# A change to a kernel

A Trainium2 kernel in raw Bass. Each change is traced through the code before it is run; then its result is given, and at the end why.

## The inputs

From the reference program:

~~~python
kernel_name = 'mk_vit_tower_d1_tok_img1024_r4_f1b3a9'
~~~

The reference program's inputs, by name, type and shape:

~~~text
x: float32 [32, 3, 96, 96]
L0_tok_W: float32 [256, 768]
L0_tok_b: float32 [256]
L0_tok_class_token: float32 [1, 1, 256]
L0_tok_pos_embedding: float32 [1, 37, 256]
L0_attn_ln1_w: float32 [256]
L0_attn_ln1_b: float32 [256]
L0_attn_q_w: float32 [256, 256]
L0_attn_q_b: float32 [256]
L0_attn_k_w: float32 [256, 256]
L0_attn_k_b: float32 [256]
L0_attn_v_w: float32 [256, 256]
L0_attn_v_b: float32 [256]
L0_attn_o_w: float32 [256, 256]
L0_attn_o_b: float32 [256]
L0_attn_ln2_w: float32 [256]
L0_attn_ln2_b: float32 [256]
L0_attn_fc_w: float32 [1024, 256]
L0_attn_fc_b: float32 [1024]
L0_attn_proj_w: float32 [256, 1024]
L0_attn_proj_b: float32 [256]
L0_ffn_gate_w: float32 [16, 256]
L0_ffn_Wg: float32 [16, 1024, 256]
L0_ffn_Wu: float32 [16, 1024, 256]
L0_ffn_Wd: float32 [16, 256, 1024]
L0_ffn_Sg: float32 [512, 256]
L0_ffn_Su: float32 [512, 256]
L0_ffn_Sd: float32 [256, 512]
~~~

## The kernel

This version passes the check below. Parts that the changes do not touch are left out, as marked.

~~~python
from contextlib import ExitStack
import numpy as np
import concourse.bass as bass
from concourse import mybir
P = 128
IMAGES, GRID, PATCH_K = 32, 36, 768
SEQ = GRID + 1
T = IMAGES * SEQ
TILES = -(-T // P)
TP = TILES * P
D = 256
KC = D // P
TKC = PATCH_K // P
H, HD = 16, 16
HH = H // 2
MLP = 1024
MC = MLP // P
# ... lines 18 to 23 stand in the diff
BASE = SEQ + 2
BITS = 30
ROUNDS = BITS // 2
# ... lines 27 to 40 left out
K_ID, K_TRI = 0, P
# ... lines 42 to 45 left out
KCOLS = K_IOTA + HC
# ... lines 47 to 50 left out
U32 = mybir.dt.uint32
# ... lines 52 to 54 left out
class Step:
    def __init__(self, i, c):
        self.i, self.c, self.par = i, c, c % 2
    @property
    def n(self):
        return self.i * 2 + self.c
    @property
    def half(self):
        return self.i + self.c // 2
    def off(self, k):
        return Step(self.i, self.c + k)
    def times(self, per, plus):
        return self.i * (2 * per) + (self.c * per + plus)
def vit_tower(nc, patches, sel, wtok, base, wqkv, bias, wo, wfc, wproj, cols, gate,
              wsh, wsd, wex, consts, out):
    with ExitStack() as ctx:
        def sb(name, shape, dt=F32):
            return ctx.enter_context(nc.sbuf_tensor(name, shape, dt))
        def sem(name):
            return ctx.enter_context(nc.semaphore(name))
# ... lines 75 to 81 stand in the diff
            return bank[(3, 2)[j % 2]] if j < EARLY else bank[(3, 2, 5, 6)[j % 4]]
        ps_sd = [bank[b][:, h * D:(h + 1) * D] for b in (4, 7, 5, 6) for h in range(2)]
        ps_gate, ps_up, ps_down = (bank[2], bank[5]), (bank[3], bank[6]), (bank[4], bank[7])
        ps_xt, ps_ot = bank[0], bank[1]
        rows = nc.dram_tensor("token_rows", (TP, ROW), F32).ap()
        parts = nc.dram_tensor("bias_parts", (len(PARTS), BIASES), BF16).ap()
        kst = sb("kst", [P, KCOLS])
        ident = kst[:, K_ID:K_ID + P]
# ... lines 90 to 128 left out
        hsh_s = sb("hsh_s", [P, TP])
# ... lines 130 to 136 left out
        yT = sb("yT", [P, KC, TP])
# ... lines 138 to 152 left out
        iota_b = sb("iota_b", [P, HC], BF16)
        cgt = sb("cgt", [P, E])
        late16, n_hot, n_dig = late[:].bitcast(BF16), TILES * 2 * HC, TILES * E * 4
        onehot = [late16[:, b * n_hot:(b + 1) * n_hot].rearrange("p (t e c) -> p t e c", e=2, c=HC) for b in range(2)]
        digits = late16[:, 2 * n_hot:2 * n_hot + n_dig].rearrange("p (t e k) -> p t e k", e=E, k=4)
        slotf = sb("slotf", [HC, E, 4])
        warm = sb("warm", [1, 2])
        slot = sb("slot", [HC, E, 2], U32)
        gel_sh = sb("gel_sh", [P, 512])
        flat3 = lambda t: t[:].rearrange("p k n -> p (k n)")
        hshT = [flat3(wtok_s)[:, 0:TP], flat3(wqkv_s)[:, 0:TP], wex_s[1][:, WGU:WGU + TP], hsh_s[:]]
        as16 = lambda t: flat3(t).bitcast(F16)
        n16 = WGU // HALVES
        def w16(par, part, piece):
            if par == 0:
                return as16((wfc_s, wproj_s)[part])[:, piece * n16:(piece + 1) * n16]
            if part == 0:
                return as16(wsh_s)[:, piece * n16:(piece + 1) * n16]
# ... lines 171 to 180 stand in the diff
            taken += n
            assert taken <= SCRATCH
            return scratch[:, taken - n:taken]
        xgT = [part(KC * C).rearrange("p (k c) -> p k c", k=KC) for _ in range(2)]
        x16 = [[part(KC * C // 2).bitcast(F16).rearrange("p (k c) -> p k c", k=KC) for _ in range(2)] for _ in range(2)]
# ... lines 186 to 192 stand in the diff
        dn_in = [sem(f"dn_in{b}") for b in range(2)]
# ... lines 194 to 199 stand in the diff
        a_stats, a_shift, a_rstd, x0_made, xh_made = sem("a_stats"), sem("a_shift"), sem("a_rstd"), sem("x0_made"), sem("xh_made")
        xh_turned, xnT_made = sem("xh_turned"), sem("xnT_made")
        qk_done, v_done, neg_made, exp_made, v_made = sem("qk_done"), sem("v_done"), sem("neg_made"), sem("exp_made"), sem("v_made")
        qk_made = sem("qk_made")
        prod_made, num_done = sem("prod_made"), sem("num_done")
        attnT_made, o_done = sem("attnT_made"), sem("o_done")
        x1_made, c_stats, c_rstd, x2_made = sem("x1_made"), sem("c_stats"), sem("c_rstd"), sem("x2_made")
        x2_turned, x2T_made = sem("x2_turned"), sem("x2T_made")
        fc_done, hid_made = sem("fc_done"), sem("hid_made")
        proj_done, hx_made, h2_made = sem("proj_done"), sem("hx_made"), sem("h2_made")
        f_stats, f_rstd, y_made = sem("f_stats"), sem("f_rstd"), sem("y_made")
        y_turned, yT_made = sem("y_turned"), sem("yT_made")
        v_passed, a_passed, p_passed = sem("v_passed"), sem("a_passed"), sem("p_passed")
        v_chain, p_chain = sem("v_chain"), sem("p_chain")
        logits_done, centred, exps_made, scores_made = sem("logits_done"), sem("centred"), sem("exps_made"), sem("scores_made")
        cmp_made, counted = sem("cmp_made"), sem("counted")
        split_made, prefixed = sem("split_made"), sem("prefixed")
        digits_made, hot_made, slots_done, slots_made = sem("digits_made"), sem("hot_made"), sem("slots_done"), sem("slots_made")
        sgu_done, sgel_made, shid_made = sem("sgu_done"), sem("sgel_made"), sem("shid_made")
        sd_done, init_made = sem("sd_done"), sem("init_made")
        slot_copied = sem("slot_copied")
        row_in = [sem(f"row_in{b}") for b in range(2)]
        whi_made, wlo_made = sem("whi_made"), sem("wlo_made")
        xhi_made, xlo_made = sem("xhi_made"), sem("xlo_made")
        x_turned, xgT_made = sem("x_turned"), sem("xgT_made")
        egu_done, egel_made, ehid_made = sem("egu_done"), sem("egel_made"), sem("ehid_made")
        down_done, eoT_made, e_turned, eo_made = sem("down_done"), sem("eoT_made"), sem("e_turned"), sem("eo_made")
        scattered, weight_made = sem("scattered"), sem("weight_made")
        FOUND_LATE = 5
        BESIDE_PAIR = (range(0, 3), range(3, 6), range(6, 8), ())
        block = ctx.enter_context(nc.Block())
        SPAN = 2 * P
# ... lines 232 to 238 stand in the diff
        QUOTA = 4
        BESIDE = [max(0, min(QUOTA, STEPS - BEFORE - r * QUOTA)) or QUOTA for r in range(ROUNDS)]
        HIDE = {r: [j for j in range(EARLY, len(SHARED)) if max(1, -(-(4 * (j - EARLY + 1) - BEFORE) // QUOTA)) == r]
                for r in range(ROUNDS)}
        @block.sync
        def _(sp):
            def load_patch(s):
                sp.dma_start(patch_s[s.par][:], patches[s.n]).then_inc(patch_in[s.par], 16)
                sp.dma_start(sel_s[s.par][:], sel[s.n]).then_inc(patch_in[s.par], 16)
            sp.dma_start(wtok_s[:], wtok).then_inc(w_in["tok"], 16)
            load_patch(Step(0, 0))
            sp.dma_start(base_s[:], base).then_inc(w_in["tok"], 16)
            sp.wait_ge(bias_made, 5)
            sp.dma_start(parts.rearrange("n (p j) -> p n j", p=P), bpart[:]).then_inc(bias_out, 16)
            load_patch(Step(0, 1))
            sp.wait_ge(ones_made, 1)
            sp.wait_ge(bias_out, 16)
            for n, q in enumerate(PARTS):
                sp.dma_start(bias_s[q:q + 1, :], parts[n:n + 1, :]).then_inc(bias_in, 16)
            sp.dma_start(wo_s[:], wo).then_inc(w_in["o"], 16)
            sp.dma_start(wfc_s[:], wfc).then_inc(w_in["fc"], 16)
            sp.dma_start(wproj_s[:], wproj).then_inc(w_in["proj"], 16)
            def load_gu(s, e):
                sp.dma_start(wex_s[s.par][:, 0:WGU], wex[e, :, 0:WGU]).then_inc(gu_in[s.par], 16)
            def load_dn(s, e):
                sp.dma_start(wex_s[s.par][:, WGU:WEX], wex[e, :, WGU:WEX]).then_inc(dn_in[s.par], 16)
            def store_y(s):
                sp.wait_ge(y_made, s.times(1, 1))
                sp.dma_start(rows[bass.ds(s.n * P, P), 0:D], y_s[s.par][:]).then_inc(y_out[s.par], 16)
            def next_patch(s):
                sp.wait_ge(tok_done, s.times(1, -1))
                load_patch(s)
            next_patch(Step(0, 2))
            sp.dma_start(gate_s[:], gate).then_inc(w_in["moe"], 16)
            sp.dma_start(wsh_s[:], wsh).then_inc(w_in["moe"], 16)
            sp.dma_start(wsd_s[:], wsd).then_inc(w_in["moe"], 16)
            next_patch(Step(0, 3))
            next_patch(Step(0, 4))
# ... lines 277 to 288 stand in the diff
            sp.wait_ge(sd_done, TILES)
            load_dn(Step(0, 1), 1)
            for t in range(0, TILES, 2):
                sp.wait_ge(init_made, t + 2)
                sp.dma_start(out[t * P:(t + 2) * P, :].rearrange("(t p) d -> p t d", p=P), h_all[:, t:t + 2, :]).then_inc(init_out, 16)
            def next_gu(s):
                sp.wait_ge(wlo_made, s.times(HALVES, -HALVES))
                load_gu(s, s.n)
            def next_dn(s):
                sp.wait_ge(down_done, s.times(1, -1))
                load_dn(s, s.n)
            next_gu(Step(0, 2))
            with sp.Fori(0, E // 2 - 2) as i:
# ... lines 302 to 308 left out
        def _(gp):
            gp.memset(bias_s[:], 0.0)
            gp.memset(nhalf[:], -0.5)
            gp.memset(minus[:], -1.0)
# ... lines 313 to 318 stand in the diff
                gp.wait_ge(p_chain, base_count(1))
                return gp.tensor_tensor(rstd[:, k:k + 1], tmp[:, k:k + 1], nhalf[:], ALU.pow)
            def shift_of(k, at):
# ... lines 322 to 325 left out
            def norm_c(s, at):
                gp.wait_ge(c_stats, s.times(1, 1))
                gp.wait_ge(x2_made, s.times(1, 0))
                inverse_root(1, mv[:, 1, 1:2], at).then_inc(p_chain, 1)
                shift_of(1, at).then_inc(c_rstd, 1)
            def norm_a(s, at):
                gp.wait_ge(a_stats, s.times(1, 1))
                gp.wait_ge(xh_made, s.times(1, 0))
                inverse_root(0, mv[:, 0, 1:2], at).then_inc(p_chain, 1)
                shift_of(0, at).then_inc(a_shift, 1)
                gp.tensor_tensor(tmp[:, 4:5], rstd[:, 0:1], rstd[:, 0:1], ALU.mult).then_inc(p_chain, 1)
                gp.wait_ge(p_chain, at(4))
                gp.tensor_tensor(tmp[:, 5:6], tmp[:, 4:5], mv[:, 0, 1:2], ALU.mult).then_inc(p_chain, 1)
                gp.wait_ge(p_chain, at(5))
                inverse_root(3, tmp[:, 5:6], lambda k: at(5 + k)).then_inc(a_rstd, 1)
            def norm_f(s, at):
                gp.wait_ge(f_stats, s.times(1, 1))
                gp.wait_ge(y_made, s.times(1, 0))
                inverse_root(2, mv[:, 2, 1:2], at).then_inc(p_chain, 1)
                shift_of(2, at).then_inc(f_rstd, 1)
            def sum_hx(s):
# ... lines 347 to 371 stand in the diff
                    gp.wait_ge(x_turned, s.times(1, -1))
                    gp.wait_ge(weight_made, s.times(2, -2))
                for k in range(2):
                    b = 2 * s.par + k
                    gp.sem_inc(p_passed, 1)
                    gp.indirect_dma_start(xg[b][:], None, rows, bass.IndirectOffsetOnAxis(slot_g[b][:], 0))\
                      .then_inc(row_in[s.par], 16)
            def scatter(s, k):
                b = 2 * s.par + k
                gp.wait_ge(eo_made, s.times(2, 1 + k))
                if not (isinstance(s.n, int) and s.n == 0):
                    gp.wait_ge(scattered, s.times(32, 0))
                gp.sem_inc(p_passed, 1)
# ... lines 385 to 394 stand in the diff
            gather(Step(0, 0), True)
            gather(Step(0, 1), True)
            gather(Step(0, 2), False)
            gp.wait_ge(init_out, 16 * TILES // 2)
            turn_rows(Step(0, 1), False)
            with gp.Fori(0, E // 2 - 2) as i:
# ... lines 401 to 406 left out
        def _(act):
# ... lines 408 to 415 left out
            def copy_h(s):
                act.wait_ge(tok_done, s.times(1, 1))
                act.activation(h_all[:, s.n, :], ps_tok[:, 0:D], ACT.Copy).then_inc(h_copied, 1)
# ... lines 419 to 421 left out
            def norm_a(s):
                act.wait_ge(a_shift, s.times(1, 1))
                norm(x_all[:, s.n, :], h_all[:, s.n, :], 0, x0_made)
            def norm_c(s):
                act.wait_ge(c_rstd, s.times(1, 1))
                norm(x2[s.par][:], x_all[:, s.n, :], 1, x2_made)
            def norm_f(s, has_older=True):
                act.wait_ge(f_rstd, s.times(1, 1))
                if has_older:
                    act.wait_ge(y_out[s.par], s.half * 16)
                norm(y_s[s.par][:], h_all[:, s.n, :], 2, y_made)
            def scale_xh(s):
                act.wait_ge(a_rstd, s.times(1, 1))
                act.wait_ge(x0_made, s.times(1, 1))
                act.sem_inc(a_passed, 1)
                act.activation(xh[s.par][:], x_all[:, s.n, :], ACT.Copy, scale=rstd[:, 3:4]).then_inc(xh_made, 1)
# ... lines 438 to 442 left out
            def turn_xn(s):
                act.wait_ge(xh_turned, s.times(1, 1))
                affine(xnT, ps_xn, COL_LN1W, COL_LN1B).then_inc(xnT_made, 1)
            def negate_qk(s):
                act.wait_ge(qk_done, s.times(1, 1))
                act.wait_ge(qk_made, s.times(1, 0))
# ... lines 449 to 455 left out
            def turn_attn(s):
                act.wait_ge(num_done, s.times(2, 2))
                act.activation(attnT[:].rearrange("p k t -> p (k t)"), ps_at, ACT.Copy).then_inc(attnT_made, 1)
            def turn_x2(s):
                act.wait_ge(x2_turned, s.times(1, 1))
                affine(x2T, ps_tr, COL_LN2W, COL_LN2B).then_inc(x2T_made, 1)
            def gelu(s):
                for g in range(2):
                    act.wait_ge(fc_done, s.times(2, g + 1))
                    for k in range(4):
                        m = 4 * g + k
                        last = act.activation(hidT[:, m, :], ps_fc[g][:, k * P:(k + 1) * P], ACT.Gelu,
                                              bias=colc[:, COL_FCB + m:COL_FCB + m + 1])
                    last.then_inc(hid_made, 1)
            def turn_y(s):
                act.wait_ge(y_turned, s.times(1, 1))
                act.activation(yT[:, :, bass.ds(s.n * P, P)], ps_y.rearrange("p (k t) -> p k t", k=KC),
                               ACT.Copy).then_inc(yT_made, 1)
            act.wait_ge(w_in["consts"], 32)
            copy_h(Step(0, 0))
            norm_a(Step(0, 0))
            scale_xh(Step(0, 0))
            copy_h(Step(0, 1))
            turn_xn(Step(0, 0))
# ... lines 480 to 482 left out
            norm_a(Step(0, 1))
            scale_xh(Step(0, 1))
            turn_xn(Step(0, 1))
            def gelu_shared(j):
                act.wait_ge(sgu_done, j + 1)
                if j >= 2:
                    act.wait_ge(shid_made, j - 1)
# ... lines 490 to 552 stand in the diff
            act.activation(score[:], score[:], ACT.Exp).then_inc(exps_made, 1)
            def split_w(s, pieces):
                for n in pieces:
# ... lines 556 to 560 left out
            for j in range(EARLY, len(SHARED)):
                gelu_shared(j)
                if j - EARLY < HALVES:
                    split_w(Step(0, 0), (j - EARLY,))
# ... lines 565 to 592 left out
            with act.Fori(0, E // 2 - 1) as i:
# ... lines 594 to 598 left out
        def _(ve):
# ... lines 600 to 612 left out
            ve.tensor_copy(iota_b[:], kst[:, K_IOTA:K_IOTA + HC]).then_inc(v_passed, 1)
# ... lines 614 to 630 left out
            def normalise(s, at):
                ve.wait_ge(v_chain, at)
                ve.tensor_tensor(qkt[:], qkt[:], rden[:].unsqueeze(2).to_broadcast([P, H, H]), ALU.mult).then_inc(v_chain, 1)
# ... lines 634 to 639 left out
            def a_moments(s, at):
                ve.wait_ge(h_copied, s.times(1, 1))
                ve.wait_ge(a_rstd, s.times(1, 0))
                moments(0, h_all[:, s.n, :], at, a_stats)
            def c_moments(s, at):
                ve.wait_ge(o_done, s.times(1, 1))
                ve.wait_ge(x0_made, s.times(1, 1))
                ve.tensor_tensor(x_all[:, s.n, :], ps_o[:, 0:D], x_all[:, s.n, :], ALU.add).then_inc(x1_made, 1)
                ve.wait_ge(x1_made, s.times(1, 1))
                ve.wait_ge(c_rstd, s.times(1, 0))
                moments(1, x_all[:, s.n, :], at, c_stats)
            def f_moments(s, at):
                ve.wait_ge(proj_done, s.times(1, 1))
                ve.wait_ge(hx_made, s.times(1, 1))
                ve.tensor_tensor(h_all[:, s.n, :], ps_proj[:, 0:D], hx[:], ALU.add).then_inc(h2_made, 1)
                ve.wait_ge(h2_made, s.times(1, 1))
                ve.wait_ge(f_rstd, s.times(1, 0))
                moments(2, h_all[:, s.n, :], at, f_stats)
            def combine(s):
                ve.wait_ge(exp_made, s.times(1, 1))
                ve.scalar_tensor_tensor(qk[s.par][:], ps_qk[:], 0.0, expo[:], ALU.max, ALU.add).then_inc(qk_made, 1)
# ... lines 661 to 734 stand in the diff
                ins.then_inc(v_chain, 1)
                ve.wait_ge(v_chain, chain)
            lg = ps_logit[:, 0:TILES * E].rearrange("p (t e) -> p t e", e=E)
# ... lines 738 to 765 left out
            for r in range(ROUNDS):
# ... lines 767 to 769 left out
                if r:
                    chain += 1
                    ve.tensor_tensor(cand[:], cand[:], gain2[:], ALU.bitwise_or).then_inc(v_chain, 1)
                if bit:
                    link(ve.tensor_scalar(step3[:], step3[:], 2, None, ALU.logical_shift_right))
                    chain += 1
                    ve.tensor_tensor(next3[:], step3[:], cand[:].unsqueeze(1).to_broadcast([P, 3, E]), ALU.bitwise_or)\
                      .then_inc(v_chain, 1)
                for j in HIDE[r]:
                    shared_hidden(j)
# ... lines 780 to 790 left out
            for k, op in enumerate((ALU.is_gt, ALU.is_equal)):
# ... lines 792 to 802 left out
            link(ve.tensor_scalar(gef[:, 1], pos[:], float(HC) - 0.5, None, ALU.is_gt))
            link(ve.tensor_scalar(gef[:, 0], pos[:], float(HC) - 0.5, None, ALU.is_lt))
            for k, col in enumerate((K_CHUNK, K_PART)):
# ... lines 806 to 809 left out
            link(ve.scalar_tensor_tensor(flat(pos_b[:]), flat(gef[:, 1]), -float(HC), flat(pos[:]), ALU.mult, ALU.add))
            iota = iota_b[:].unsqueeze(1).unsqueeze(1).to_broadcast([P, TILES, 2, HC])
            def hot(q):
                if q >= 2:
                    ve.wait_ge(slots_done, q - 1)
                a = pos_b[:, :, 2 * q:2 * q + 2].unsqueeze(3).to_broadcast([P, TILES, 2, HC])
                ve.tensor_tensor(onehot[q % 2], a, iota, ALU.is_equal).then_inc(hot_made, 1)
            def tokens(q):
                ve.wait_ge(slots_done, q + 1)
                f = slotf[:, 2 * q:2 * q + 2, :]
                ve.tensor_copy(f.rearrange("p e k -> p (e k)"), ps_slot[0:HC, 8 * q:8 * q + 8]).then_inc(slots_made, 1)
                ve.wait_ge(slots_made, q + 1)
# ... lines 822 to 831 stand in the diff
            shared_out(1)
            hot(2)
            tokens(1)
# ... lines 835 to 846 left out
                                        1 / SPLIT ** 2, gel[p % 2], ALU.mult, ALU.mult).then_inc(ehid_made, 1)
            def take_weight(s):
                if not (isinstance(s.n, int) and s.n < 2):
# ... lines 850 to 865 stand in the diff
                take_weight(s)
                if not last:
                    copy_slot(s.off(2))
                for p in range(PAIRS):
# ... lines 870 to 872 left out
                    if p == 2 and nxt:
                        split_x(s.off(1))
                    if nxt:
# ... lines 876 to 882 left out
            with ve.Fori(0, (E - 3 - FOUND_LATE) // 2) as i:
# ... lines 884 to 890 left out
        def _(pe):
            def turn_two(dst, src, done):
                for k in range(KC):
                    last = pe.transpose(dst[:, k * P:(k + 1) * P], src[:, k * P:(k + 1) * P], ident)
# ... lines 895 to 897 left out
            def embed(s, part=None):
                cut = TKC // 2
                if part != 1:
                    pe.wait_ge(patch_in[s.par], s.half * 32 + 32)
                    if not (isinstance(s.n, int) and s.n == 0):
                        pe.wait_ge(h_copied, s.times(1, 0))
                    pe.matmul(ps_tok[:, 0:D], sel_s[s.par][:], base_s[:], start=True, stop=False)
                for k in range(cut if part == 1 else 0, cut if part == 0 else TKC):
                    last = pe.matmul(ps_tok[:, 0:D], patch_s[s.par][:, k, :], wtok_s[:, k, :], start=False, stop=(k == TKC - 1))
                if part != 0:
                    last.then_inc(tok_done, 1)
            def turn_xh(s):
                pe.wait_ge(xh_made, s.times(1, 1))
                if not (isinstance(s.n, int) and s.n == 0):
                    pe.wait_ge(v_made, s.times(1, 0))
                turn_two(ps_xn, xh[s.par], xh_turned)
            def project_qk(s):
                if not (isinstance(s.n, int) and s.n == 0):
                    pe.wait_ge(qk_made, s.times(1, 0))
# ... lines 917 to 926 left out
            def project_attn(s):
                pe.wait_ge(attnT_made, s.times(1, 1))
                if not (isinstance(s.n, int) and s.n == 0):
                    pe.wait_ge(x1_made, s.times(1, 0))
                add_bias(ps_o, B_O, D)
                for k in range(KC):
                    last = pe.matmul(ps_o[:, 0:D], attnT[:, k, :], wo_s[:, k, :], start=False, stop=(k == KC - 1))
                last.then_inc(o_done, 1)
            def turn_x2(s):
                pe.wait_ge(x2_made, s.times(1, 1))
                turn_two(ps_tr, x2[s.par], x2_turned)
            def mlp(s):
                pe.wait_ge(x2T_made, s.times(1, 1))
                for m in range(MC):
                    for k in range(KC):
                        last = pe.matmul(ps_fc[m // 4][:, (m % 4) * P:(m % 4 + 1) * P], wfc_s[:, k, m * P:(m + 1) * P],
                                         x2T[:, k, :], start=(k == 0), stop=(k == KC - 1))
                    if m % 4 == 3:
                        last.then_inc(fc_done, 1)
# ... lines 946 to 952 stand in the diff
                        pe.wait_ge(hid_made, s.times(2, m // 4 + 1))
                    last = pe.matmul(ps_proj[:, 0:D], hidT[:, m, :], wproj_s[:, m, :], start=False, stop=(m == MC - 1))
                last.then_inc(proj_done, 1)
            def turn_y(s):
# ... lines 957 to 963 stand in the diff
                        last = pe.matmul(ps_at[:, g * P:(g + 1) * P], prod_v[g][:, j * P:(j + 1) * P], ident,
                                         is_transpose=True, start=(j == 0), stop=(j == H - 1))
                    last.then_inc(num_done, 1)
            def shared_gate_up(j):
# ... lines 968 to 970 left out
                if j == 1:
                    pe.wait_ge(qk_made, TILES)
# ... lines 973 to 987 left out
            def early(*blocks):
                for j in blocks:
                    for _ in shared_gate_up(j):
                        pass
            def keep_busy(n):
                for _ in range(n):
# ... lines 994 to 997 left out
            embed(Step(0, 0))
            embed(Step(0, 1))
            pe.wait_ge(w_in["consts"], 32)
            keep_busy(4)
            turn_xh(Step(0, 0))
            keep_busy(4)
            pe.wait_ge(bias_in, 16 * len(PARTS))
            pe.wait_ge(w_in["qkv"], 16)
            project_v(Step(0, 0))
            project_qk(Step(0, 0))
# ... lines 1008 to 1063 stand in the diff
            pe.wait_ge(yT_made, TILES)
            logits(TILES - 1).then_inc(logits_done, 1)
            def shared_down(t):
# ... lines 1067 to 1076 left out
            def chain_of(parts):
                for part in parts:
                    yield from part
            filler = chain_of([shared_gate_up(j) for j in range(EARLY, len(SHARED))] + [shared_down(t) for t in range(TILES)])
            def fill(n):
                for _ in range(n):
# ... lines 1083 to 1104 left out
            def slots(q):
# ... lines 1106 to 1108 left out
                for e in (2 * q, 2 * q + 1):
                    for t in range(TILES):
                        last = pe.matmul(ps_slot[0:HC, 4 * e:4 * e + 4], onehot[q % 2][:, t, e % 2, :], digits[:, t, e, :],
# ... lines 1112 to 1114 left out
            assert left >= 12
# ... lines 1116 to 1121 left out
            slots(2)
            def turn_x(s):
                pe.wait_ge(row_in[s.par], s.half * 32 + 32)
# ... lines 1125 to 1131 stand in the diff
            fill(4)
            def gate_up(s, p):
                if p == 0:
                    pe.wait_ge(wlo_made, s.times(HALVES, HALVES))
                    pe.wait_ge(xlo_made, s.times(1, 1))
                if not (isinstance(s.n, int) and s.n == 0 and p < 2):
                    pe.wait_ge(ehid_made, s.times(PAIRS, p - 1))
                for w, dst in ((0, ps_gate), (KC, ps_up)):
                    for x in range(2):
                        m = 2 * p + x
                        products = [(k, a, b) for k in range(KC) for a, b in ((0, 0), (0, 1), (1, 0))]
                        for n, (k, a, b) in enumerate(products):
# ... lines 1144 to 1158 left out
            def turn_eo(s):
                pe.wait_ge(eoT_made, s.times(1, 1))
                if not (isinstance(s.n, int) and s.n == 0):
                    pe.wait_ge(eo_made, s.times(2, 0))
                for b in range(2):
                    for k in range(KC):
                        last = pe.transpose(ps_ot[0:HC, b * D + k * P:b * D + (k + 1) * P], eoT[:, k, b * HC:(b + 1) * HC], ident)
# ... lines 1166 to 1190 left out
            with pe.Fori(0, (E - 1 - FOUND_LATE) // 2) as i:
# ... lines 1192 to 1196 left out
def _lay_out(inp):
    f = {k: np.asarray(v) for k, v in inp.items()}
    def chunks(w):
        return np.ascontiguousarray(w.T.reshape(-1, P, w.shape[0]).transpose(1, 0, 2))
    x = f["x"].reshape(IMAGES, 3, 6, 16, 6, 16).transpose(0, 2, 4, 1, 3, 5).reshape(IMAGES, GRID, PATCH_K)
    tok = np.zeros((TP, PATCH_K), x.dtype)
    tok[:T].reshape(IMAGES, SEQ, PATCH_K)[:, 1:] = x
    a = {"patches": np.ascontiguousarray(tok.reshape(TILES, P, TKC, P).transpose(0, 3, 2, 1))}
    sel = np.zeros((BASE, TP), np.float32)
    t = np.arange(T)
# ... lines 1207 to 1210 left out
    a["base"] = np.concatenate([f["L0_tok_pos_embedding"][0], f["L0_tok_b"][None], f["L0_tok_class_token"][0]])
# ... lines 1212 to 1218 left out
    two = lambda v: v.reshape(-1, P).T
# ... lines 1220 to 1233 left out
    c[:, K_LIM:K_LIM + TILES * E] = np.where(tt * P + np.arange(P)[:, None] < T, 2.0, -1.0)
    c[:, K_IOTA:] = np.arange(HC)
    a["consts"] = c
    return {k: np.ascontiguousarray(v) for k, v in a.items()}
_ORDER = ["patches", "sel", "wtok", "base", "wqkv", "bias", "wo", "wfc", "wproj", "cols", "gate",
          "wsh", "wsd", "wex", "consts"]
def kernel(**inputs):
# ... lines 1241 to 1246 left out
    args.append(nc.dram_tensor("out_rows", (TP, D), F32, kind="ExternalOutput").ap())
    vit_tower(nc, *args)
    r = _run(nc, [{f"in_{n}": laid[n] for n in _ORDER}], core_ids=[0])
    return r.results[0]["out_rows"][:T].reshape(IMAGES, SEQ, D)
~~~

## The check

Each version is built for the chip and then run in the instruction-level simulator with its race detector on. The run must end, and the outputs must be finite and agree with the reference within bounds. A version can fail by a data race, a semaphore race, a deadlock, NaN or inf, wrong values, a read of memory that it has not written, or a refusal by the build. The simulator fills memory that was never written with NaN and refuses most reads of bytes that still belong to an earlier tile. The race detector takes semaphore waits and drains, with what follows from them, as order. Queue order serves between TensorE's matmuls and transposes, except in the row-tile case below; on another engine it does not order a compute instruction's write after an earlier compute instruction's read, whatever the distance. It also counts as data races, when nothing orders them, two engines on one PSUM bank and 32-partition quadrant, reads included; two matmuls from different row tiles of one tiling mode into one bank and quadrant; and two Pool instructions in which different Q7 cores both read or both write the same 16 partitions, the cores being counted from each operand's start partition. A wait on an engine's compute instruction covers its earlier compute instructions. Most reads of SBUF or PSUM bytes last written under another tensor's name are refused, padding included.

## Change 1, to the kernel above

~~~diff
--- before.py
+++ after.py
@@ -18,6 +18,7 @@
 E = 16
 C = int(T * 2.0 / E)
 HC = C // 2
+HR = -(-HC // 16) * 16
 SH = 512
 SC = SH // P
 ROW = D + E
@@ -75,7 +76,7 @@
         bank = [ctx.enter_context(nc.psum_tensor(f"bank{n}", [P, 512], F32)) for n in range(8)]
         ps_tok, ps_tr, ps_qk, ps_v, ps_o = bank[0], bank[1], bank[2], bank[3], bank[4]
         ps_fc, ps_proj = (bank[5], bank[6]), bank[7]
-        ps_at = bank[0][:, D:2 * D]
+        ps_at = bank[1][:, D:2 * D]
         ps_xn, ps_y = bank[3][:, D:2 * D], bank[7][:, D:2 * D]
         ps_logit, ps_count, ps_prefix, ps_slot = bank[0], bank[1], bank[0], bank[0][:, 320:320 + 4 * E]
         def ps_shared(j):
@@ -171,10 +172,11 @@
             if piece < 6:
                 return as16(wtok_s)[:, piece * n16:(piece + 1) * n16]
             return as16(wqkv_s)[:, (piece - 6) * n16:(piece - 5) * n16]
-        slot_g = [sb(f"slot_g{b}_{k}", [HC, 1], U32) for b in range(2) for k in range(2)]
-        slot_s = [sb(f"slot_s{b}_{k}", [HC, 1], U32) for b in range(2) for k in range(2)]
+        slot_g = [sb(f"slot_g{b}_{k}", [HR, 1], U32) for b in range(2) for k in range(2)]
+        slot_s = [sb(f"slot_s{b}_{k}", [HR, 1], U32) for b in range(2) for k in range(2)]
+        assert T + 2 * (HR - HC) <= TP
         weight = [sb(f"weight{b}_{k}", [HC, 1]) for b in range(2) for k in range(2)]
-        xg = [sb(f"xg{b}_{k}", [HC, ROW]) for b in range(2) for k in range(2)]
+        xg = [sb(f"xg{b}_{k}", [HR, ROW]) for b in range(2) for k in range(2)]
         taken = 0
         def part(n):
             nonlocal taken
@@ -186,7 +188,8 @@
         gel = [part(2 * C) for _ in range(2)]
         hexT = part(MC * C).rearrange("p (m c) -> p m c", m=MC)
         eoT = part(KC * C).rearrange("p (k c) -> p k c", k=KC)
-        eo = [part(D)[0:HC] for _ in range(4)]
+        eo_all = part(4 * D)[0:HR]
+        eo = [eo_all[:, n * D:(n + 1) * D] for n in range(4)]
         w_in = {n: sem(f"in_{n}") for n in ("bias", "consts", "tok", "qkv", "o", "fc", "proj", "moe")}
         patch_in = [sem(f"patch_in{b}") for b in range(2)]
         gu_in = [sem(f"gu_in{b}") for b in range(2)]
@@ -194,6 +197,7 @@
         y_out = [sem(f"y_out{b}") for b in range(2)]
         score_out = sem("score_out")
         init_out = sem("init_out")
+        spare_made, eo_cleared = sem("spare_made"), sem("eo_cleared")
         ones_made, casts_made, bias_made = sem("ones_made"), sem("casts_made"), sem("bias_made")
         bias_out, bias_in = sem("bias_out"), sem("bias_in")
         tok_done, h_copied = sem("tok_done"), sem("h_copied")
@@ -232,7 +236,7 @@
         width = lambda lo: min(SPAN, T - lo)
         rows_of = lambda t: min(P, T - t * P)
         SHARED = [(lo, m) for lo in range(0, TP, SPAN) for m in range(SC)]
-        EARLY = 9
+        EARLY = 8
         REUSE = lambda j: 2 if j < EARLY + 2 else 4
         STEPS = 4 * (len(SHARED) - EARLY)
         BEFORE = 4
@@ -277,12 +281,11 @@
             load_gu(Step(0, 0), 0)
             load_dn(Step(0, 0), 0)
             load_gu(Step(0, 1), 1)
-            with sp.Fori(0, 2) as i:
-                for c in (1, 2):
-                    next_patch(Step(i, c + 4))
-                    store_y(Step(i, c - 1))
-            next_patch(Step(0, TILES - 1))
-            for t in range(4, TILES):
+            for t in range(5, TILES):
+                next_patch(Step(0, t))
+                if t >= 7:
+                    store_y(Step(0, t - 7))
+            for t in range(TILES - 7, TILES):
                 store_y(Step(0, t))
             sp.wait_ge(scores_made, 1)
             sp.dma_start(rows[:, D:ROW].rearrange("(t p) e -> p t e", p=P), score[:]).then_inc(score_out, 16)
@@ -313,6 +316,8 @@
             gp.memset(ones_b[:], 1.0)
             gp.memset(warm[:], 0.0).then_inc(ones_made, 1)
             gp.wait_ge(ones_made, 1)
+            for n, idx in enumerate(slot_g + slot_s):
+                gp.iota(idx[:], [[0, 1]], base=T - HC + (n % 2) * (HR - HC), channel_multiplier=1).then_inc(spare_made, 1)
             def inverse_root(k, var, base_count):
                 gp.sem_inc(p_passed, 1)
                 gp.tensor_scalar(tmp[:, k:k + 1], var, EPS, None, ALU.add).then_inc(p_chain, 1)
@@ -347,25 +352,26 @@
                 gp.wait_ge(x1_made, s.times(1, 1))
                 gp.wait_ge(h2_made, s.times(1, 0))
                 gp.tensor_tensor(hx[:], h_all[:, s.n, :], x_all[:, s.n, :], ALU.add).then_inc(hx_made, 1)
-            for t in range(3):
-                norm_a(Step(0, t), lambda k, t=t: 6 * t + k)
-            def turn(s):
-                at = lambda k: s.times(12, 6 + k)
-                norm_c(s.off(-1), at)
-                sum_hx(s.off(-1))
-                norm_a(s.off(2), lambda k: at(3 + k))
-                norm_f(s.off(-1), lambda k: at(9 + k))
-            with gp.Fori(0, 3) as i:
-                turn(Step(i, 1))
-                turn(Step(i, 2))
-            turn(Step(0, 7))
-            count = 6 + 12 * 8
-            for c in (TILES - 2, TILES - 1, TILES):
-                s = Step(0, c - 1)
-                norm_c(s, lambda k: count + k)
-                sum_hx(s)
-                norm_f(s, lambda k: count + 3 + k)
-                count += 6
+            count = 0
+            def after(n):
+                nonlocal count
+                count += n
+                base = count - n
+                return lambda k: base + k
+            norm_a(Step(0, 0), after(6))
+            norm_a(Step(0, 1), after(6))
+            for t in range(TILES + 1):
+                s = Step(0, t)
+                if t + 2 < TILES:
+                    norm_a(s.off(2), after(6))
+                if t == TILES:
+                    norm_f(s.off(-2), after(3))
+                if t >= 1:
+                    norm_c(s.off(-1), after(3))
+                    sum_hx(s.off(-1))
+                if 2 <= t < TILES:
+                    norm_f(s.off(-2), after(3))
+            norm_f(Step(0, TILES - 1), after(3))
             def gather(s, first):
                 gp.wait_ge(slot_copied, s.times(2, 2))
                 if not first:
@@ -385,10 +391,12 @@
                 gp.indirect_dma_start(out, bass.IndirectOffsetOnAxis(slot_s[b][:], 0), eo[b], None,
                                       compute_op=ALU.add).then_inc(scattered, 16)
             def turn_rows(s, last):
-                scatter(s.off(-1), 0)
                 if not last:
                     gather(s.off(2), False)
-                scatter(s.off(-1), 1)
+                for k in range(2):
+                    scatter(s.off(-1), k)
+            gp.wait_ge(num_done, 2 * TILES)
+            gp.memset(eo_all, 0.0).then_inc(eo_cleared, 1)
             for b in range(2):
                 gp.wait_ge(y_out[b], 16 * TILES // 2)
             gp.wait_ge(score_out, 16)
@@ -490,63 +498,53 @@
                 n = width(SHARED[j][0])
                 act.activation(gel_sh[:, (j % 2) * SPAN:(j % 2) * SPAN + n], ps_shared(j)[:, 0:n],
                                ACT.Gelu).then_inc(sgel_made, 1)
-            def turn(s, older, prev, nxt, third, blocks=()):
-                if nxt:
+            copy_h(Step(0, 2))
+            def turn(t, blocks=()):
+                s = Step(0, t)
+                if t + 1 < TILES:
                     load_exp()
-                if prev:
+                if t >= 1:
                     turn_attn(s.off(-1))
-                if older:
-                    norm_f(s.off(-2), not isinstance(s.n, int) or s.n >= 4)
-                if nxt:
+                if t + 1 < TILES:
                     copy_v(s.off(1))
                     negate_qk(s.off(1))
                     exp_qk(s.off(1))
-                if prev:
-                    norm_c(s.off(-1))
-                if older:
-                    turn_y(s.off(-2))
+                if t + 2 < TILES:
+                    norm_a(s.off(2))
+                    scale_xh(s.off(2))
                 for j in blocks:
                     gelu_shared(j)
-                if prev:
+                if t >= 1:
+                    norm_c(s.off(-1))
                     turn_x2(s.off(-1))
-                if third:
-                    copy_h(s.off(2))
-                if prev:
+                if t + 2 < TILES:
+                    turn_xn(s.off(2))
+                if t >= 3:
+                    turn_y(s.off(-3))
+                if t + 3 < TILES:
+                    copy_h(s.off(3))
+                if t >= 1:
                     gelu(s.off(-1))
-                if third:
-                    norm_a(s.off(2))
-                    scale_xh(s.off(2))
-                    turn_xn(s.off(2))
-            turn(Step(0, 0), False, False, True, True)
-            for c in (1, 2, 3):
-                turn(Step(0, c), c > 1, True, True, True)
-            with act.Fori(0, 2) as i:
-                turn(Step(i, 4), True, True, True, True)
-                turn(Step(i, 5), True, True, True, True)
-            turn(Step(0, 8), True, True, True, False, (0,))
+                if t >= 2:
+                    norm_f(s.off(-2), t >= 4)
+            for t in range(TILES - 2):
+                turn(t)
+            turn(TILES - 2, (0,))
+            turn(TILES - 1, (1, 2))
             s9 = Step(0, TILES - 1)
-            s8 = s9.off(-1)
-            turn_attn(s8)
-            norm_f(s8.off(-1))
-            norm_c(s8)
-            gelu_shared(1)
-            turn_y(s8.off(-1))
-            gelu_shared(2)
-            turn_x2(s8)
-            gelu(s8)
+            turn_attn(s9)
+            norm_f(s9.off(-1))
             gelu_shared(3)
             gelu_shared(4)
-            turn_attn(s9)
-            norm_f(s8)
             norm_c(s9)
-            turn_y(s8)
+            turn_x2(s9)
             gelu_shared(5)
+            turn_y(s9.off(-2))
+            turn_y(s9.off(-1))
+            gelu(s9)
             gelu_shared(6)
-            turn_x2(s9)
+            norm_f(s9)
             gelu_shared(7)
-            gelu(s9)
-            norm_f(s9)
-            gelu_shared(8)
             load_exp()
             turn_y(s9)
             act.wait_ge(centred, 1)
@@ -661,74 +659,61 @@
             a_moments(Step(0, 0), lambda k: k)
             a_moments(Step(0, 1), lambda k: 1 + k)
             combine(Step(0, 0))
-            CHAIN = 10
             def shared_hidden(j):
                 lo, m = SHARED[j]
                 ve.wait_ge(sgel_made, j + 1)
                 n = width(lo)
                 ve.tensor_tensor(hshT[m][:, lo:lo + n], ps_shared(j)[:, SPAN:SPAN + n],
                                  gel_sh[:, (j % 2) * SPAN:(j % 2) * SPAN + n], ALU.mult).then_inc(shid_made, 1)
-            def turn(s, at, prev, nxt, third, blocks=()):
-                n = 0
-                def gain():
-                    nonlocal n
-                    n += 1
-                    return at(n)
-                ve.wait_ge(qk_made, s.times(1, 1))
+            chain = 2
+            def after(n):
+                nonlocal chain
+                chain += n
+                base = chain - n
+                return lambda k: base + k
+            def turn(t, blocks=()):
+                s = Step(0, t)
+                ve.wait_ge(qk_made, t + 1)
                 qk_product(s, 1)
-                product1 = gain()
-                if prev:
-                    c_moments(s.off(-1), lambda k, n=n: at(n + k))
-                    gain()
-                if prev:
-                    ve.wait_ge(num_done, s.times(2, 0))
+                product1 = after(1)(1)
+                if t >= 1:
+                    ve.wait_ge(num_done, 2 * t)
                 qk_product(s, 0)
-                product0 = gain()
+                product0 = after(1)(1)
+                if t + 2 < TILES:
+                    a_moments(s.off(2), after(1))
+                if t >= 2:
+                    f_moments(s.off(-2), after(1))
                 qk_sum(s, 1, product1)
-                gain()
+                after(1)
+                if t >= 1:
+                    c_moments(s.off(-1), after(1))
+                for j in blocks:
+                    shared_hidden(j)
                 qk_sum(s, 0, product0)
-                sum0 = gain()
-                if third:
-                    a_moments(s.off(2), lambda k, n=n: at(n + k))
-                    gain()
+                sum0 = after(1)(1)
                 ve.wait_ge(v_chain, sum0)
                 ve.tensor_reduce(den[:], qkt[:], AX, ALU.add).then_inc(v_chain, 1)
-                summed = gain()
+                summed = after(1)(1)
                 ve.wait_ge(v_chain, summed)
                 ve.reciprocal(rden[:], den[:]).then_inc(v_chain, 1)
-                inverted = gain()
-                normalise(s, inverted)
-                scaled = gain()
+                normalise(s, after(1)(1))
+                scaled = after(1)(1)
                 v_product(s, 0, scaled)
                 v_product(s, 1, scaled)
-                if nxt:
+                if t + 1 < TILES:
                     combine(s.off(1))
-                for j in blocks:
-                    shared_hidden(j)
-                if prev:
-                    f_moments(s.off(-1), lambda k, n=n: at(n + k))
-                    gain()
-                return n
-            chain = 2
-            chain += turn(Step(0, 0), lambda k: 2 + k, False, True, True)
-            assert chain == CHAIN
-            at = lambda s: lambda k: s.times(CHAIN, k)
-            with ve.Fori(0, 3) as i:
-                for c in (1, 2):
-                    turn(Step(i, c), at(Step(i, c)), True, True, True)
-            turn(Step(0, 7), at(Step(0, 7)), True, True, True)
-            chain = CHAIN * 8
-            chain += turn(Step(0, 8), lambda k: CHAIN * 8 + k, True, True, False, (0,))
-            chain += turn(Step(0, 9), lambda k, c=chain: c + k, True, False, False, (1, 2))
+            for t in range(TILES - 1):
+                turn(t)
+            turn(TILES - 1, (0, 1, 2))
             s9 = Step(0, TILES - 1)
-            shared_hidden(3)
-            shared_hidden(4)
-            c_moments(s9, lambda k: chain + k)
-            for j in (5, 6, 7):
+            f_moments(s9.off(-1), after(1))
+            c_moments(s9, after(1))
+            for j in (3, 4, 5):
                 shared_hidden(j)
-            f_moments(s9, lambda k: chain + 1 + k)
-            shared_hidden(8)
-            chain += 2
+            f_moments(s9, after(1))
+            shared_hidden(6)
+            shared_hidden(7)
             def link(ins):
                 nonlocal chain
                 chain += 1
@@ -822,10 +807,12 @@
                 link(ve.scalar_tensor_tensor(slot[:, 2 * q:2 * q + 2, :], f[:, :, 0:2], float(P), f[:, :, 2:4], ALU.mult, ALU.add))
             def copy_slot(s):
                 for k in range(2):
-                    ve.tensor_copy(slot_g[2 * s.par + k][:], slot[:, s.n, k:k + 1]).then_inc(slot_copied, 1)
+                    ve.tensor_copy(slot_g[2 * s.par + k][0:HC], slot[:, s.n, k:k + 1]).then_inc(slot_copied, 1)
             hot(0)
             hot(1)
             tokens(0)
+            ve.wait_ge(spare_made, 8)
+            ve.wait_ge(eo_cleared, 1)
             copy_slot(Step(0, 0))
             copy_slot(Step(0, 1))
             shared_out(0)
@@ -850,16 +837,16 @@
                     ve.wait_ge(eo_made, s.times(2, -2))
                 ve.wait_ge(row_in[s.par], s.half * 32 + 32)
                 for k in range(2):
-                    ve.tensor_copy(weight[2 * s.par + k][:], xg[2 * s.par + k][:, bass.ds(s.n + D, 1)]).then_inc(weight_made, 1)
+                    ve.tensor_copy(weight[2 * s.par + k][:], xg[2 * s.par + k][0:HC, bass.ds(s.n + D, 1)]).then_inc(weight_made, 1)
             def weigh(s):
                 if not (isinstance(s.n, int) and s.n < 2):
                     ve.wait_ge(scattered, s.times(32, -32))
                 for k in range(2):
-                    ve.tensor_copy(slot_s[2 * s.par + k][:], slot[:, s.n, k:k + 1])
+                    ve.tensor_copy(slot_s[2 * s.par + k][0:HC], slot[:, s.n, k:k + 1])
                 ve.wait_ge(e_turned, s.times(1, 1))
                 ve.wait_ge(weight_made, s.times(2, 2))
                 for k in range(2):
-                    ve.tensor_scalar(eo[2 * s.par + k], ps_ot[0:HC, k * D:(k + 1) * D],
+                    ve.tensor_scalar(eo[2 * s.par + k][0:HC], ps_ot[0:HC, k * D:(k + 1) * D],
                                      weight[2 * s.par + k][:], None, ALU.mult).then_inc(eo_made, 1)
             def expert(s, first, last, q=None):
                 nxt = not isinstance(s.n, int) or s.n < E - 1
@@ -946,7 +933,8 @@
             def project_mlp(s):
                 if not (isinstance(s.n, int) and s.n == 0):
                     pe.wait_ge(h2_made, s.times(1, 0))
-                    pe.wait_ge(yT_made, s.times(1, 0))
+                if s.n >= 2:
+                    pe.wait_ge(yT_made, s.n - 1)
                 add_bias(ps_proj, B_PROJ, D)
                 for m in range(MC):
                     if m % 4 == 0:
@@ -957,7 +945,6 @@
                 pe.wait_ge(y_made, s.times(1, 1))
                 turn_two(ps_y, y_s[s.par], y_turned)
             def sum_values(s):
-                pe.wait_ge(h_copied, TILES if isinstance(s.n, int) and s.n > TILES - 3 else s.times(1, 3))
                 for g in range(2):
                     pe.wait_ge(prod_made, s.times(2, g + 1))
                     for j in range(H):
@@ -1008,56 +995,50 @@
             keep_busy(10)
             turn_xh(Step(0, 1))
             keep_busy(4)
-            def turn(s, older, prev, nxt, third, blocks=()):
-                if nxt:
+            embed(Step(0, 2))
+            def turn(t, blocks=()):
+                s = Step(0, t)
+                if t >= 1:
+                    sum_values(s.off(-1))
+                if t + 1 < TILES:
                     project_v(s.off(1))
-                if prev:
+                if t >= 1:
                     project_attn(s.off(-1))
-                if nxt:
+                if t + 1 < TILES:
                     project_qk(s.off(1))
-                if third:
-                    embed(s.off(2), 0)
-                if older:
-                    turn_y(s.off(-2))
+                if t + 3 < TILES:
+                    embed(s.off(3))
                 early(*blocks)
-                if prev:
+                if t >= 1:
                     turn_x2(s.off(-1))
-                if third:
-                    embed(s.off(2), 1)
-                if prev:
+                if t + 2 < TILES:
+                    turn_xh(s.off(2))
+                if t >= 3:
+                    turn_y(s.off(-3))
+                if t >= 1:
                     mlp(s.off(-1))
                     project_mlp(s.off(-1))
-                sum_values(s)
-                if third:
-                    turn_xh(s.off(2))
-            turn(Step(0, 0), False, False, True, True)
+            turn(0)
             pe.wait_ge(w_in["o"], 16)
             pe.wait_ge(w_in["fc"], 16)
             pe.wait_ge(w_in["proj"], 16)
-            turn(Step(0, 1), False, True, True, True)
-            with pe.Fori(0, 3) as i:
-                turn(Step(i, 2), True, True, True, True)
-                turn(Step(i, 3), True, True, True, True)
+            for t in range(1, TILES - 2):
+                turn(t)
             pe.wait_ge(w_in["moe"], 48)
-            turn(Step(0, 8), True, True, True, False, (0,))
+            turn(TILES - 2, (0,))
+            turn(TILES - 1, (1, 2))
             s9 = Step(0, TILES - 1)
-            s8 = s9.off(-1)
-            project_attn(s8)
-            early(1, 2)
-            turn_y(s8.off(-1))
-            turn_x2(s8)
-            mlp(s8)
-            project_mlp(s8)
             sum_values(s9)
+            project_attn(s9)
             early(3, 4)
-            project_attn(s9)
-            turn_y(s8)
-            early(5, 6)
             turn_x2(s9)
-            early(7)
+            early(5)
+            turn_y(s9.off(-2))
+            turn_y(s9.off(-1))
             mlp(s9)
+            pe.wait_ge(yT_made, TILES - 1)
             project_mlp(s9)
-            early(8)
+            early(6, 7)
             for t in range(TILES - 1):
                 logits(t)
             turn_y(s9)
@@ -1125,7 +1106,7 @@
                 for b in range(2):
                     for k in range(KC):
                         last = pe.transpose(ps_xt[:, k * C + b * HC:k * C + (b + 1) * HC],
-                                            xg[2 * s.par + b][:, k * P:(k + 1) * P], ident[0:HC, 0:HC])
+                                            xg[2 * s.par + b][0:HC, k * P:(k + 1) * P], ident[0:HC, 0:HC])
                 last.then_inc(x_turned, 1)
             pe.wait_ge(slots_made, E // 2 - FOUND_LATE)
             turn_x(Step(0, 0))
~~~

### Trace

1. Inventory, in diff order.
   - `HR` is added. HC = 148/2 = 74, so HR = 80.
   - `ps_at` moves from bank 0 to bank 1, columns 256:512.
   - `slot_g`, `slot_s` and `xg` grow to 80 partitions.
   - `eo` becomes four slices of `eo_all`.
   - `spare_made` and `eo_cleared` are new; `EARLY` goes from 9 to 8.
   - SP: patch loads and y stores are unrolled and reordered.
   - Pool: eight `iota`s, a new norm order, gather before scatter, and a memset of `eo_all`.
   - ACT, VE, PE: turns are unrolled. `sum_values(t-1)` opens turn t, f work lags by two tiles and `turn_y` by three; the tails are rewritten.
   - PE waits: `project_mlp` now waits `yT_made` at s.n-1, and `sum_values` loses its `h_copied` wait.
   - VE: `copy_slot`, `weigh` and `take_weight` use rows 0:HC. PE: `turn_x` does too.

2. Indices and space. T = 1184 and TP = 1280, so the assert reads 1184 + 12 <= 1280. The iota base is 1110 for even n and 1116 for odd n, so partitions 74..79 hold 1184..1189 or 1190..1195. These are rows inside `rows` and `out`. `eo_all` takes the same 4*D of scratch as before. The widened tiles add partitions and no bytes per partition. `copy_slot` overwrites rows 0:74 only after `ve.wait_ge(spare_made, 8)`, which orders it behind all eight iotas.

3. Padding of `eo`. The scatter reads 80 rows while `weigh` writes 74. Who writes 74..79? `gp.memset(eo_all, 0.0)` does, and VE waits `eo_cleared`. Adding zeros to spare rows leaves the result alone.

4. `ps_at` in bank 1 beside `ps_tr`. `sum_values(t-1)` writes it and ACT `turn_attn` reads it, raising `attnT_made` to t. `project_attn(t-1)` waits for t before `turn_x2(t-1)` writes bank 1. ACT then reads `ps_tr`, and `mlp` waits `x2T_made` before the next `sum_values`. Both halves alternate under waits. Removing the `h_copied` wait matches `ps_at` leaving bank 0, and `embed` keeps its own.

5. Chain counts on VE. They start at 2. Turn 0 adds product1, product0, a, sum1, sum0, den, rden and normalise, giving 10. Turn 5 adds those eight plus f and c, ten in all. The `after` closures bind their base at the call, so the counts agree with program order. Pool uses 6 for a, 3 for c and 3 for f, in call order; the last trip t=10 runs norm_f(8), norm_c(9), sum_hx(9), and norm_f(9) follows after the loop.

6. Could back-to-back moments collide? In turn t, `a_moments(t+2)` precedes `f_moments(t-2)`. The latter issues the h2 add and waits `h2_made`, which covers the earlier VE instructions.

7. Deadlock, middle trip t=5. ACT copied h(7) in turn 4, so `a_moments(7)` can run. `f_moments(3)` needs `project_mlp(3)` from PE turn 4, which needs gelu(3) from ACT turn 4 and h2(2) from VE turn 4. `norm_f(3)` waits `y_out[1]` >= 16, which is store_y(1). That follows next_patch(8), which needs tok_done 7, from embed(6) in PE turn 3. No cycle there.

8. Deadlock, shared blocks. early(2) needs shid 1, from `shared_hidden(0)` in VE turn 9, which needs gelu_shared(0) in ACT turn 8. early(3,4) need shid 2 and 3, also from turn 9. early(5) needs hidden(3), which follows `c_moments(9)`, whose `o_done` comes from the earlier `project_attn(9)`. These drain. Lines 968 to 970 are left out; nothing is claimed about them.

9. Bank 7 in the loop: `ps_proj` in columns 0:256, `ps_y` in 256:512. PE turn t issues `turn_y(t-3)`. Has VE finished reading `ps_proj` of tile t-2? `turn_x2(t-1)` waits x2_made t, which needs c_stats t; `c_moments(t-1)` comes after `f_moments(t-2)` on VE, and its wait on `x1_made` covers that read. Next, `project_mlp(t-1)` waits `yT_made` at t-2, meaning tiles 0..t-3 are read. So one transpose pair is written and read before bank 7 is touched again.

10. Bank 7 in the tail. PE turn 9 handles turn_y(6), and `project_mlp(8)` waits yT_made 7. The tail then issues
   `early(5)`, `turn_y(s9.off(-2))`, `turn_y(s9.off(-1))`, `mlp(s9)`, `pe.wait_ge(yT_made, TILES - 1)`.
   Two `turn_y` calls stand together. The body is only `pe.wait_ge(y_made, s.times(1, 1))` and `turn_two(ps_y, y_s[s.par], y_turned)`. Both calls write the same 256 columns of bank 7; there is one `ps_y`, without parity.

11. Does the second call's wait hold it behind ACT's read of tile 7? It needs y_made >= 9, raised by `norm_f(8)`. The ACT tail is turn_attn(9), `norm_f(s9.off(-1))` (tile 8), gelu_shared(3), (4), norm_c(9), turn_x2(9), gelu_shared(5), `turn_y(s9.off(-2))`, `turn_y(s9.off(-1))`. norm_f(8) is before ACT `turn_y(7)`, so y_made is 9 before the tile 7 read even begins. PE already knows this through x2_made 10, which is later on ACT than norm_f(8).

12. Could another line order it? ACT's read waits y_turned 8, raised by PE's first pair. PE then starts tile 8's transposes into the same bytes with no further wait. The left-out end of `turn_two` receives only dst, src and done, with no tile number, and serves three callers. The `yT_made` 9 wait stands after both writes. VE's hidden blocks order nothing against this ACT read either.

13. Consequence: a TensorE write and a ScalarE read of bank 7, all quadrants, are unordered. The Trainium skill's PSUM page says such a pair on one bank and quadrant collides, with no arbitration by hardware. ACT's tile 7 copy into `yT` may also hold tile 8's values. The old tail put mlp and `project_mlp`, with its yT_made wait, between its turn_y(7) and turn_y(8), and that separation is gone.

14. Remaining places. gather(s+2) before scatter(s-1) keeps its waits on x_turned and weight_made. Sliced `xg[...][0:HC]` reads rows that the gather wrote. Neither shows a fault in the printed lines.

15. Weighing: the build and waits show no refusal or cycle. The missing order between PE `turn_y(8)` and ACT `turn_y(7)` exists on every schedule, so the race detector is expected to report bank 7 first; wrong values would only follow from it.

Verdict before the run: it fails with a data race (chance of passing: 5 in 100).

### Result

The version failed with a data race.

~~~text
PsumBankConflict: PSUM bank conflict (core 0): Activation READ(bank7) and the earlier PE WRITE(bank7) both use PSUM bank 7, partitions 0-31, and nothing orders them: the earlier instruction is PE instruction #823 and engine Activation is only synchronized with PE instructions through #821.
Prior Instruction I-3901 :  PE Matmult out=[dt.float32@bank7_set+384:[[512, 128], [1, 128]]] in=[dt.float32@kst_set:[[810, 128], [1, 128]], dt.float32@y_s0_set+128:[[256, 128], [1, 128]]] start_tensor_calc=True stop_tensor_calc=True is_transpose=True tile_size=(128, 128) tile_position=(0, 0)  update:S[y_turned]++1
Current Instruction I-1232 : ACT Activation wait:S[y_turned]>=8 out=[dt.float32@yT_set+896:[[2560, 128], [1280, 2], [1, 128]]] in=[dt.float32@bank7_set+256:[[512, 128], [1, 256]], 0, 1, 0] func=ActivationFunctionType.Copy  update:S[yT_made]++1
~~~

## Trying a fix

Steps 10 to 13 found it: I-3901 is PE instruction #823, ending tile 8's pair from `y_s0`; I-1232 is ACT's tile 7 read of `bank7`, whose `y_turned` 8 orders PE only through #821. PE must wait for `yT_made` 8 between both `turn_y` calls.

~~~diff
--- before.py
+++ after.py
@@ -1035,4 +1035,5 @@
             early(5)
             turn_y(s9.off(-2))
+            pe.wait_ge(yT_made, TILES - 2)
             turn_y(s9.off(-1))
             mlp(s9)
~~~

ACT raises `yT_made` to 8 as its tile 7 read ends, so tile 8's transposes follow that read. No cycle appears: ACT's earlier `gelu_shared(5)` needs `early(5)`, already issued, and hidden block 3, which follows `c_moments(9)` and the issued `project_attn(9)`. The other bank 7 handovers hold by `project_mlp` and `x2_made`. A fault in the expert phase, such as the scratch clearing or padded scatters, may still be hidden, so a pass is likely but not sure. Chance of passing: 77 in 100.

The patched version passed the check.

The run confirms that the wait closes the bank 7 conflict and that the tail ends; the patched version was not run on a chip. The patch cures the fault and keeps all of the change. It puts PE's transposes of tile 8, and `mlp(s9)` behind them in the queue, after ACT's tile 7 read, which stands behind `gelu_shared(5)`. The forecast named too few waits for the other bank 7 handovers: `project_mlp(s9)` itself waits only for `yT_made` 8, so tile 8's read is protected by the tail's `pe.wait_ge(yT_made, TILES - 1)`, and VE's read of `ps_proj` for tile 9 is ordered before the last `turn_y(s9)` by `y_made` 10. The pass also settles, for the check, the forecast's doubt about scratch clearing and padded scatters.

## Why change 1 failed

The deciding rule comes from the check: a TensorE write and a ScalarE read of one bank and quadrant are a data race when nothing orders them; the Trainium skill's PSUM page says of the chip that such a pair must not overlap. Before the change, `project_mlp(s8)` stood between the two `turn_y` calls, and its `yT_made` wait, 8 there, protected tile 7's read. On a chip an overlap raises `PSUM_COLLISION` and can corrupt data, and tile 7 may be overwritten before it is copied (not run).

The trace in hindsight. The trace's forecast was right, with the right cause. Steps 10 to 12 decided it, and they hold. Step 8's "early(2) needs shid 1" and its other shared-block counts rest partly on left-out lines of `shared_gate_up`; the patched version settles only that its own run ends. Step 13's wrong-value consequence was not shown by a run.

To carry over. When a reordering puts two TensorE writes of one PSUM bank and quadrant next to each other, and another engine reads the first, look for a wait that orders the second write after that read; a wait on the producer of the second input gives this only where that producer's signal is itself ordered after the read.
